# A change to a kernel

A Trainium2 kernel in raw Bass. Each change is traced through the code before it is run; then its result is given, and at the end why.

## The kernel

This version passes the check below.

~~~python
import concourse.bass as bass
from concourse import mybir
from contextlib import ExitStack
def build_deep_fm(nc, dense, sparse, table, w1x, w2t, b2c, fwc, wlx, out):
    fp32 = mybir.dt.float32
    i32 = mybir.dt.int32
    ALU = mybir.AluOpType
    ACT = mybir.ActivationFunctionType
    AX = mybir.AxisListType
    P = 128
    B, DS = dense.shape
    F = sparse.shape[1]
    CATS = table.shape[0] // F
    W = table.shape[1]
    E = W - 1
    H1 = w1x.shape[1]
    H2 = w2t.shape[1]
    HC = H1 // P
    TILES = B // P
    X = w1x.shape[0]
    LAG = 4
    ctx = ExitStack()
    with ctx:
        def sb(name, shape, dt=fp32):
            return ctx.enter_context(nc.sbuf_tensor(name, shape, dt))
        def pb(name, shape):
            return ctx.enter_context(nc.psum_tensor(name, shape, fp32))
        def sem(name):
            return ctx.enter_context(nc.semaphore(name))
        idx_raw = sb("idx_raw", [P, TILES * F], i32)
        idx_low = sb("idx_low", [P, TILES * F], i32)
        idx_wrap = sb("idx_wrap", [P, TILES * F], i32)
        idx_clip = sb("idx_clip", [P, TILES * F], i32)
        field_base = sb("field_base", [P, TILES, F], i32)
        row_idx = sb("row_idx", [P, TILES * F], i32)
        idx_now = [sb(f"idx_now{k}", [P, F], i32) for k in range(LAG)]
        rows = [sb(f"rows{k}", [P, F * W]) for k in range(LAG)]
        squares = sb("squares", [P, LAG, F * E])
        sum_sq = sb("sum_sq", [P, LAG, E])
        sum_emb = sb("sum_emb", [P, LAG, W])
        half_sq = sb("half_sq", [P, LAG, E])
        dense_sb = sb("dense_sb", [P, TILES * DS])
        x = sb("x", [P, LAG, P])
        xT = sb("xT", [X, LAG, P])
        h1 = sb("h1", [P, LAG, HC * P])
        h2 = sb("h2", [P, LAG, P])
        y = sb("y", [P, TILES])
        ident = sb("ident", [P, P])
        w1_sb = sb("w1_sb", [X, H1])
        w2_sb = sb("w2_sb", [P, HC, H2])
        b2_sb = sb("b2_sb", [H2, 1])
        fw_sb = sb("fw_sb", [H2, 1])
        wl_sb = sb("wl_sb", [X, 1])
        xT_ps = [pb(f"xT_ps{i}", [P, P]) for i in range(2)]
        h1_ps = [pb(f"h1_ps{i}", [P, HC * P]) for i in range(2)]
        h2_ps = [pb(f"h2_ps{i}", [H2, P]) for i in range(2)]
        y_ps = [pb(f"y_ps{i}", [P, 1]) for i in range(2)]
        idx_in = sem("idx_in")
        dense_in = sem("dense_in")
        weights_in = sem("weights_in")
        base_made = sem("base_made")
        ident_made = sem("ident_made")
        idx_step = sem("idx_step")
        idx_set = sem("idx_set")
        gathered = [sem(f"gathered{k}") for k in range(LAG)]
        squared = sem("squared")
        reduced = sem("reduced")
        x_fixed = sem("x_fixed")
        pooled_half = sem("pooled_half")
        x_made = sem("x_made")
        xT_done = sem("xT_done")
        xT_copied = sem("xT_copied")
        h1_done = sem("h1_done")
        h1_made = sem("h1_made")
        h2_done = sem("h2_done")
        h2_made = sem("h2_made")
        y_done = sem("y_done")
        y_made = sem("y_made")
        stored = sem("stored")
        block = ctx.enter_context(nc.Block())
        @block.sync
        def _(sp):
            sp.dma_start(idx_raw[:, :], sparse.rearrange("(p t) f -> p (t f)", p=P)).then_inc(idx_in, 16)
            sp.dma_start(dense_sb[:, :], dense.rearrange("(p t) d -> p (t d)", p=P)).then_inc(dense_in, 16)
            sp.dma_start(w1_sb[:, :], w1x).then_inc(weights_in, 16)
            sp.dma_start(w2_sb[:, :, :], w2t.rearrange("(c p) n -> p c n", p=P)).then_inc(weights_in, 16)
            sp.dma_start(b2_sb[:, :], b2c).then_inc(weights_in, 16)
            sp.dma_start(fw_sb[:, :], fwc).then_inc(weights_in, 16)
            sp.dma_start(wl_sb[:, :], wlx).then_inc(weights_in, 16)
            sp.wait_ge(y_made, TILES)
            sp.dma_start(out.rearrange("(p t) o -> p (t o)", p=P), y[:, :]).then_inc(stored, 16)
            sp.wait_ge(stored, 16)
        @block.gpsimd
        def _(pool):
            pool.iota(field_base[:, :, :], pattern=[[0, TILES], [CATS, F]], base=0,
                      channel_multiplier=0).then_inc(base_made, 1)
            pool.memset(ident[:, :], 0.0).then_inc(ident_made, 1)
            pool.wait_ge(ident_made, 1)
            pool.affine_select(out=ident[:, :], in_=ident[:, :], compare_op=ALU.not_equal, fill=1.0,
                               base=0, pattern=[[-1, P]], channel_multiplier=1).then_inc(ident_made, 1)
            with pool.Fori(0, TILES // LAG) as g:
                for k in range(LAG):
                    pool.wait_ge(idx_set, g * LAG + (k + 1))
                    pool.nop(nofuse=True)
                    for f in range(F):
                        pool.indirect_dma_start(
                            out=rows[k][:, f * W:(f + 1) * W], out_offset=None,
                            in_=table[:, :],
                            in_offset=bass.IndirectOffsetOnAxis(ap=idx_now[k][:, f:f + 1], axis=0),
                        ).then_inc(gathered[k], 16)
        @block.vector
        def _(dve):
            dve.wait_ge(idx_in, 16)
            nc.vector.tensor_scalar(idx_low[:, :], idx_raw[:, :], CATS - 1, None, ALU.min).then_inc(idx_step, 1)
            dve.wait_ge(idx_step, 1)
            nc.vector.tensor_scalar(idx_wrap[:, :], idx_low[:, :], 0, CATS, ALU.is_lt, ALU.mult).then_inc(idx_step, 1)
            dve.wait_ge(idx_step, 2)
            nc.vector.tensor_tensor(idx_clip[:, :], idx_low[:, :], idx_wrap[:, :], ALU.add).then_inc(idx_step, 1)
            dve.wait_ge(idx_step, 3)
            dve.wait_ge(base_made, 1)
            nc.vector.scalar_tensor_tensor(
                row_idx[:, :], idx_clip[:, :], 0, field_base[:, :, :].rearrange("p t f -> p (t f)"),
                ALU.max, ALU.add).then_inc(idx_step, 1)
            dve.wait_ge(idx_step, 4)
            for k in range(LAG):
                nc.vector.tensor_copy(idx_now[k][:, :], row_idx[:, k * F:(k + 1) * F]).then_inc(idx_set, 1)
            dve.wait_ge(dense_in, 16)
            nc.vector.memset(x[:, :, :], 1.0).then_inc(x_fixed, 1)
            def tile(g, k, set_next=True):
                t = g * LAG + k
                dve.wait_ge(gathered[k], (g + 1) * (16 * F))
                nc.vector.tensor_reduce(
                    sum_emb[:, k, :], rows[k][:, :].rearrange("p (f w) -> p w f", w=W),
                    AX.X, ALU.add).then_inc(reduced, 1)
                dve.wait_ge(squared, t + 1)
                nc.vector.tensor_reduce(
                    sum_sq[:, k, :], squares[:, k, :].rearrange("p (f e) -> p e f", e=E),
                    AX.X, ALU.add).then_inc(reduced, 1)
                dve.wait_ge(reduced, 2 * t + 2)
                if set_next:
                    nc.vector.tensor_copy(idx_now[k][:, :],
                                          row_idx[:, bass.ds((t + LAG) * F, F)]).then_inc(idx_set, 1)
                nc.vector.tensor_copy(x[:, k, E:W], sum_emb[:, k, E:W])
                nc.vector.tensor_copy(x[:, k, W:W + DS], dense_sb[:, bass.ds(t * DS, DS)])
                nc.vector.scalar_tensor_tensor(half_sq[:, k, :], sum_emb[:, k, 0:E], 0.5, sum_emb[:, k, 0:E],
                                               ALU.mult, ALU.mult).then_inc(pooled_half, 1)
                dve.wait_ge(pooled_half, t + 1)
                nc.vector.scalar_tensor_tensor(x[:, k, 0:E], sum_sq[:, k, :], -0.5, half_sq[:, k, :],
                                               ALU.mult, ALU.add).then_inc(x_made, 1)
                dve.wait_ge(xT_done, t + 1)
                nc.vector.tensor_copy(xT[:, k, :], xT_ps[k % 2][0:X, :]).then_inc(xT_copied, 1)
            with dve.Fori(0, TILES // LAG - 1) as g:
                for k in range(LAG):
                    tile(g, k)
            for k in range(LAG):
                tile(TILES // LAG - 1, k, set_next=False)
        @block.scalar
        def _(act):
            act.wait_ge(weights_in, 16 * 5)
            def tile(g, k):
                t = g * LAG + k
                act.wait_ge(gathered[k], (g + 1) * (16 * F))
                nc.scalar.activation(
                    squares[:, k, :].rearrange("p (f e) -> p f e", e=E),
                    rows[k][:, :].rearrange("p (f w) -> p f w", w=W)[:, :, 0:E],
                    ACT.Square).then_inc(squared, 1)
                act.wait_ge(h1_done, t + 1)
                nc.scalar.activation(h1[:, k, :], h1_ps[k % 2][:, :], ACT.Relu).then_inc(h1_made, 1)
                act.wait_ge(h2_done, t + 1)
                nc.scalar.activation(h2[:, k, :], h2_ps[k % 2][:, :], ACT.Relu, bias=b2_sb[:, 0:1]).then_inc(h2_made, 1)
                act.wait_ge(y_done, t + 1)
                nc.scalar.activation(y[:, bass.ds(t, 1)], y_ps[k % 2][:, :], ACT.Sigmoid).then_inc(y_made, 1)
            with act.Fori(0, TILES // LAG) as g:
                for k in range(LAG):
                    tile(g, k)
        @block.tensor
        def _(pe):
            pe.wait_ge(ident_made, 2)
            pe.wait_ge(weights_in, 16 * 5)
            def tile(g, k):
                t = g * LAG + k
                pe.wait_ge(x_fixed, 1)
                pe.wait_ge(x_made, t + 1)
                nc.tensor.transpose(xT_ps[k % 2][:, :], x[:, k, :], ident[:, :]).then_inc(xT_done, 1)
                pe.wait_ge(xT_copied, t + 1)
                for c in range(HC):
                    last = nc.tensor.matmul(h1_ps[k % 2][:, c * P:(c + 1) * P], w1_sb[:, c * P:(c + 1) * P],
                                            xT[:, k, :], start=True, stop=True)
                last.then_inc(h1_done, 1)
                pe.wait_ge(h1_made, t + 1)
                for c in range(HC):
                    last = nc.tensor.matmul(h2_ps[k % 2][:, :], w2_sb[:, c, :], h1[:, k, c * P:(c + 1) * P],
                                            start=(c == 0), stop=(c == HC - 1))
                last.then_inc(h2_done, 1)
                nc.tensor.matmul(y_ps[k % 2][:, :], xT[:, k, :], wl_sb[:, :], start=True, stop=False)
                pe.wait_ge(h2_made, t + 1)
                nc.tensor.matmul(y_ps[k % 2][:, :], h2[:, k, :], fw_sb[:, :], start=False, stop=True).then_inc(y_done, 1)
            with pe.Fori(0, TILES // LAG) as g:
                for k in range(LAG):
                    tile(g, k)
def kernel(r_ds_input, r_sp_input, L0_rec_emb_tables, L0_rec_lin_tables, L0_rec_lin_w, L0_rec_lin_b,
           L0_rec_w1, L0_rec_b1, L0_rec_w2, L0_rec_b2, L0_rec_fw, L0_rec_fb):
    import numpy as np
    import concourse.bacc as bacc
    from concourse.bass_utils import run_bass_kernel_spmd
    ds, sp, emb, lin, lin_w, lin_b, w1, b1, w2, b2, fw, fb = (np.asarray(a) for a in (
        r_ds_input, r_sp_input, L0_rec_emb_tables, L0_rec_lin_tables, L0_rec_lin_w, L0_rec_lin_b,
        L0_rec_w1, L0_rec_b1, L0_rec_w2, L0_rec_b2, L0_rec_fw, L0_rec_fb))
    F, C, E = emb.shape
    H1, H2 = w1.shape[0], w2.shape[0]
    zero = np.zeros((1, H1), w1.dtype)
    one = np.ones((1, 1), w1.dtype)
    arrays = {
        "dense": ds,
        "sparse": sp,
        "table": np.concatenate([emb, lin], axis=2).reshape(F * C, E + 1),
        "w1x": np.concatenate([w1.T[:E], zero, w1.T[E:], b1.reshape(1, H1), zero], axis=0),
        "w2t": np.ascontiguousarray(w2.T),
        "b2c": b2.reshape(H2, 1),
        "fwc": fw.reshape(H2, 1),
        "wlx": np.concatenate([zero.reshape(H1, 1)[:E], one, lin_w.T, lin_b.reshape(1, 1), fb.reshape(1, 1)], axis=0),
    }
    nc = bacc.Bacc("TRN2", target_bir_lowering=False, num_devices=1)
    aps = [nc.dram_tensor(n, a.shape, mybir.dt.from_np(a.dtype), kind="ExternalInput").ap()
           for n, a in arrays.items()]
    out = nc.dram_tensor("out", (ds.shape[0], 1), mybir.dt.float32, kind="ExternalOutput").ap()
    build_deep_fm(nc, *aps, out)
    return run_bass_kernel_spmd(nc, [arrays], core_ids=[0]).results[0]["out"]
~~~

## The check

Each version is built for the chip and then run in the instruction-level simulator with its race detector on. The run must end, and the outputs must be finite and agree with the reference within bounds. A version can fail by a data race, a semaphore race, a deadlock, NaN or inf, wrong values, a read of memory that it has not written, or a refusal by the build. The simulator fills memory that was never written with NaN and refuses most reads of bytes that still belong to an earlier tile.

## Change 1, to the kernel above

~~~diff
--- before.py
+++ after.py
@@ -1,8 +1,9 @@
 import concourse.bass as bass
 from concourse import mybir
 from contextlib import ExitStack
-def build_deep_fm(nc, dense, sparse, table, w1x, w2t, b2c, fwc, wlx, out):
+def build_deep_fm(nc, dense, sparse, cols, table, tabs, w1x, w2t, b2c, fwc, wlx, out):
     fp32 = mybir.dt.float32
+    bf16 = mybir.dt.bfloat16
     i32 = mybir.dt.int32
     ALU = mybir.AluOpType
     ACT = mybir.ActivationFunctionType
@@ -18,55 +19,129 @@
     HC = H1 // P
     TILES = B // P
     X = w1x.shape[0]
-    LAG = 4
+    MMF = tabs.shape[0]
+    GF = F - MMF
+    TW = tabs.shape[2]
+    J = P // E
+    HIS = TW // W
+    CHUNKS = HIS // J
+    TB = 4
+    BLOCKS = TILES // TB
+    N = TB * P
+    LO_BITS = 7
+    J_BITS = 2
+    GROUP = 5
+    GROUPS = CHUNKS // GROUP
+    SUB, HI = range(2)
+    assert J == 1 << J_BITS and P == 1 << LO_BITS and CHUNKS % GROUP == 0 and MMF == 4
+    codes_dram = nc.dram_tensor("codes_dram", (2, MMF * TILES, P), bf16).ap()
     ctx = ExitStack()
     with ctx:
         def sb(name, shape, dt=fp32):
             return ctx.enter_context(nc.sbuf_tensor(name, shape, dt))
-        def pb(name, shape):
-            return ctx.enter_context(nc.psum_tensor(name, shape, fp32))
+        def pb(name, shape, dt=fp32):
+            return ctx.enter_context(nc.psum_tensor(name, shape, dt))
         def sem(name):
             return ctx.enter_context(nc.semaphore(name))
         idx_raw = sb("idx_raw", [P, TILES * F], i32)
         idx_low = sb("idx_low", [P, TILES * F], i32)
         idx_wrap = sb("idx_wrap", [P, TILES * F], i32)
-        idx_clip = sb("idx_clip", [P, TILES * F], i32)
         field_base = sb("field_base", [P, TILES, F], i32)
         row_idx = sb("row_idx", [P, TILES * F], i32)
-        idx_now = [sb(f"idx_now{k}", [P, F], i32) for k in range(LAG)]
-        rows = [sb(f"rows{k}", [P, F * W]) for k in range(LAG)]
-        squares = sb("squares", [P, LAG, F * E])
-        sum_sq = sb("sum_sq", [P, LAG, E])
-        sum_emb = sb("sum_emb", [P, LAG, W])
-        half_sq = sb("half_sq", [P, LAG, E])
+        idx_now = [sb(f"idx_now{k}", [P, GF], i32) for k in range(TB)]
+        rows = [sb(f"rows{k}", [P, GF * W]) for k in range(TB)]
+        squares = sb("squares", [P, GF * E])
+        g_sum = sb("g_sum", [P, TB, W])
+        g_sq = sb("g_sq", [P, TB, E])
+        CR = MMF * TILES
+        col_raw = sb("col_raw", [CR, P], i32)
+        col_low = sb("col_low", [CR, P], i32)
+        col_wrap = sb("col_wrap", [CR, P], i32)
+        col_clip = sb("col_clip", [CR, P], i32)
+        col_bits = sb("col_bits", [CR, 2, P], i32)
+        col_code = sb("col_code", [CR, 2, P], bf16)
+        codes = [sb(f"codes{n}", [P, 2, N], bf16) for n in range(MMF)]
+        mm_clip = sb("mm_clip", [P, MMF, TILES], i32)
+        lo_i = sb("lo_i", [P, MMF * TILES], i32)
+        chunk_i = sb("chunk_i", [P, MMF * TILES], i32)
+        lo_of = sb("lo_of", [P, MMF * TILES])
+        chunk_of = sb("chunk_of", [P, MMF * TILES])
+        column_i = sb("column_i", [P, P], i32)
+        column = sb("column", [P, P], bf16)
+        ident_bf = sb("ident_bf", [P, P], bf16)
+        whereT = sb("whereT", [P, 2, N], bf16)
+        part_i = sb("part_i", [P, 1], i32)
+        sub_i = sb("sub_i", [P, 1], i32)
+        part_id = sb("part_id", [P, 1])
+        sub_id = sb("sub_id", [P, 1])
+        stage = [sb(f"stage{k}", [P, TW]) for k in range(2)]
+        part = [[sb(f"part{s}_{n}", [P, TW], bf16) for n in range(MMF)] for s in range(3)]
+        gates = sb("gates", [P, CHUNKS + 1, N], bf16)
+        picked_emb = sb("picked_emb", [P, N])
+        picked_lin = sb("picked_lin", [HIS, N])
+        picked_sq = sb("picked_sq", [P, N])
+        emb_acc = sb("emb_acc", [P, N])
+        lin_acc = sb("lin_acc", [HIS, N])
+        sq_acc = sb("sq_acc", [P, N])
         dense_sb = sb("dense_sb", [P, TILES * DS])
-        x = sb("x", [P, LAG, P])
-        xT = sb("xT", [X, LAG, P])
-        h1 = sb("h1", [P, LAG, HC * P])
-        h2 = sb("h2", [P, LAG, P])
+        sum_all = sb("sum_all", [P, TB, W])
+        sq_all = sb("sq_all", [P, TB, E])
+        half_sq = sb("half_sq", [P, TB, E])
+        x = sb("x", [P, TB, P])
+        xT = sb("xT", [X, N])
+        h1 = sb("h1", [P, HC, N])
+        h2 = sb("h2", [P, N])
         y = sb("y", [P, TILES])
         ident = sb("ident", [P, P])
+        fold = sb("fold", [P, E])
+        ones = sb("ones", [P, 1])
         w1_sb = sb("w1_sb", [X, H1])
         w2_sb = sb("w2_sb", [P, HC, H2])
         b2_sb = sb("b2_sb", [H2, 1])
         fw_sb = sb("fw_sb", [H2, 1])
         wl_sb = sb("wl_sb", [X, 1])
-        xT_ps = [pb(f"xT_ps{i}", [P, P]) for i in range(2)]
-        h1_ps = [pb(f"h1_ps{i}", [P, HC * P]) for i in range(2)]
-        h2_ps = [pb(f"h2_ps{i}", [H2, P]) for i in range(2)]
-        y_ps = [pb(f"y_ps{i}", [P, 1]) for i in range(2)]
+        cand = [pb(f"cand{k}", [P, N]) for k in range(2)]
+        lin_cand = pb("lin_cand", [P, N])
+        where = [pb(f"where{k}", [P, 2 * N], bf16) for k in range(2)]
+        small_ps = pb("small_ps", [P, N])
+        xh_ps = pb("xh_ps", [P, N])
+        h1_ps = [pb("h1_ps0", [P, N]), small_ps]
+        sum_ps = small_ps[:, 0:TB * W].rearrange("p (i w) -> p i w", w=W)
+        sq_ps = small_ps[:, TB * W:TB * (W + E)].rearrange("p (i e) -> p i e", e=E)
+        y_ps = small_ps[:, TB * (W + E):TB * (W + E + 1)]
         idx_in = sem("idx_in")
+        cols_in = sem("cols_in")
         dense_in = sem("dense_in")
         weights_in = sem("weights_in")
+        stage_in = [sem(f"stage_in{k}") for k in range(2)]
+        codes_out = sem("codes_out")
+        codes_in = [sem(f"codes_in{n}") for n in range(MMF)]
         base_made = sem("base_made")
         ident_made = sem("ident_made")
         idx_step = sem("idx_step")
+        col_step = sem("col_step")
+        id_step = sem("id_step")
         idx_set = sem("idx_set")
-        gathered = [sem(f"gathered{k}") for k in range(LAG)]
+        consts_made = sem("consts_made")
+        part0_made = sem("part0_made")
+        rest1_made = sem("rest1_made")
+        part1_made = sem("part1_made")
+        part2_made = sem("part2_made")
+        gathered = [sem(f"gathered{k}") for k in range(TB)]
         squared = sem("squared")
         reduced = sem("reduced")
-        x_fixed = sem("x_fixed")
-        pooled_half = sem("pooled_half")
+        mm_step = sem("mm_step")
+        whereT_made = sem("whereT_made")
+        where_made = sem("where_made")
+        gates_made = sem("gates_made")
+        gates_free = sem("gates_free")
+        emb_picked = sem("emb_picked")
+        cand_free = sem("cand_free")
+        picked_squared = sem("picked_squared")
+        summed = sem("summed")
+        folded = sem("folded")
+        totals = sem("totals")
+        half_made = sem("half_made")
         x_made = sem("x_made")
         xT_done = sem("xT_done")
         xT_copied = sem("xT_copied")
@@ -81,28 +156,43 @@
         @block.sync
         def _(sp):
             sp.dma_start(idx_raw[:, :], sparse.rearrange("(p t) f -> p (t f)", p=P)).then_inc(idx_in, 16)
+            sp.dma_start(col_raw[:, :], cols).then_inc(cols_in, 16)
             sp.dma_start(dense_sb[:, :], dense.rearrange("(p t) d -> p (t d)", p=P)).then_inc(dense_in, 16)
+            sp.wait_ge(col_step, 8)
+            sp.dma_start(codes_dram.rearrange("q r p -> r q p"), col_code[:, :, :]).then_inc(codes_out, 16)
+            sp.wait_ge(codes_out, 16)
+            def load_codes(b, n):
+                src = codes_dram[:, bass.ds(b * TB + n * TILES, TB), :].rearrange("q t p -> q (t p)")
+                sp.dma_start(codes[n][:, :, :], src.unsqueeze(0).broadcast_to([P, 2, N])).then_inc(codes_in[n], 16)
+            for n in range(MMF):
+                load_codes(0, n)
             sp.dma_start(w1_sb[:, :], w1x).then_inc(weights_in, 16)
             sp.dma_start(w2_sb[:, :, :], w2t.rearrange("(c p) n -> p c n", p=P)).then_inc(weights_in, 16)
             sp.dma_start(b2_sb[:, :], b2c).then_inc(weights_in, 16)
             sp.dma_start(fw_sb[:, :], fwc).then_inc(weights_in, 16)
             sp.dma_start(wl_sb[:, :], wlx).then_inc(weights_in, 16)
-            sp.wait_ge(y_made, TILES)
+            with sp.Fori(1, BLOCKS) as b:
+                for n in range(MMF):
+                    sp.wait_ge(cand_free, b * MMF + (n - MMF + 3))
+                    load_codes(b, n)
+            sp.wait_ge(y_made, BLOCKS)
             sp.dma_start(out.rearrange("(p t) o -> p (t o)", p=P), y[:, :]).then_inc(stored, 16)
             sp.wait_ge(stored, 16)
         @block.gpsimd
         def _(pool):
             pool.iota(field_base[:, :, :], pattern=[[0, TILES], [CATS, F]], base=0,
                       channel_multiplier=0).then_inc(base_made, 1)
+            pool.iota(part_i[:, :], pattern=[[0, 1]], base=0, channel_multiplier=1).then_inc(base_made, 1)
+            pool.iota(column_i[:, :], pattern=[[1, P]], base=0, channel_multiplier=0).then_inc(base_made, 1)
             pool.memset(ident[:, :], 0.0).then_inc(ident_made, 1)
             pool.wait_ge(ident_made, 1)
             pool.affine_select(out=ident[:, :], in_=ident[:, :], compare_op=ALU.not_equal, fill=1.0,
                                base=0, pattern=[[-1, P]], channel_multiplier=1).then_inc(ident_made, 1)
-            with pool.Fori(0, TILES // LAG) as g:
-                for k in range(LAG):
-                    pool.wait_ge(idx_set, g * LAG + (k + 1))
+            with pool.Fori(0, BLOCKS) as b:
+                for k in range(TB):
+                    pool.wait_ge(idx_set, b * TB + (k + 1))
                     pool.nop(nofuse=True)
-                    for f in range(F):
+                    for f in range(GF):
                         pool.indirect_dma_start(
                             out=rows[k][:, f * W:(f + 1) * W], out_offset=None,
                             in_=table[:, :],
@@ -115,89 +205,277 @@
             dve.wait_ge(idx_step, 1)
             nc.vector.tensor_scalar(idx_wrap[:, :], idx_low[:, :], 0, CATS, ALU.is_lt, ALU.mult).then_inc(idx_step, 1)
             dve.wait_ge(idx_step, 2)
-            nc.vector.tensor_tensor(idx_clip[:, :], idx_low[:, :], idx_wrap[:, :], ALU.add).then_inc(idx_step, 1)
+            nc.vector.tensor_tensor(idx_wrap[:, :], idx_low[:, :], idx_wrap[:, :], ALU.add).then_inc(idx_step, 1)
             dve.wait_ge(idx_step, 3)
-            dve.wait_ge(base_made, 1)
+            dve.wait_ge(base_made, 3)
             nc.vector.scalar_tensor_tensor(
-                row_idx[:, :], idx_clip[:, :], 0, field_base[:, :, :].rearrange("p t f -> p (t f)"),
+                row_idx[:, :], idx_wrap[:, :], 0, field_base[:, :, :].rearrange("p t f -> p (t f)"),
                 ALU.max, ALU.add).then_inc(idx_step, 1)
             dve.wait_ge(idx_step, 4)
-            for k in range(LAG):
-                nc.vector.tensor_copy(idx_now[k][:, :], row_idx[:, k * F:(k + 1) * F]).then_inc(idx_set, 1)
-            dve.wait_ge(dense_in, 16)
-            nc.vector.memset(x[:, :, :], 1.0).then_inc(x_fixed, 1)
-            def tile(g, k, set_next=True):
-                t = g * LAG + k
-                dve.wait_ge(gathered[k], (g + 1) * (16 * F))
+            for k in range(TB):
+                nc.vector.tensor_copy(idx_now[k][:, :], row_idx[:, k * F + MMF:(k + 1) * F]).then_inc(idx_set, 1)
+            dve.wait_ge(cols_in, 16)
+            nc.vector.tensor_scalar(col_low[:, :], col_raw[:, :], CATS - 1, None, ALU.min).then_inc(col_step, 1)
+            dve.wait_ge(col_step, 1)
+            nc.vector.tensor_scalar(col_wrap[:, :], col_low[:, :], 0, CATS, ALU.is_lt, ALU.mult).then_inc(col_step, 1)
+            dve.wait_ge(col_step, 2)
+            nc.vector.tensor_tensor(col_wrap[:, :], col_low[:, :], col_wrap[:, :], ALU.add).then_inc(col_step, 1)
+            dve.wait_ge(col_step, 3)
+            nc.vector.tensor_scalar(col_clip[:, :], col_wrap[:, :], 0, None, ALU.max).then_inc(col_step, 1)
+            dve.wait_ge(col_step, 4)
+            nc.vector.tensor_scalar(col_bits[:, SUB, :], col_clip[:, :], LO_BITS, J - 1,
+                                    ALU.arith_shift_right, ALU.bitwise_and).then_inc(col_step, 1)
+            nc.vector.tensor_scalar(col_bits[:, HI, :], col_clip[:, :], LO_BITS, None,
+                                    ALU.arith_shift_right).then_inc(col_step, 1)
+            dve.wait_ge(col_step, 6)
+            for q in (SUB, HI):
+                nc.vector.tensor_copy(col_code[:, q, :], col_bits[:, q, :]).then_inc(col_step, 1)
+            nc.vector.tensor_scalar(mm_clip[:, :, :], idx_wrap[:, :].rearrange("p (t f) -> p f t", f=F)[:, 0:MMF, :],
+                                    0, None, ALU.max).then_inc(mm_step, 1)
+            dve.wait_ge(mm_step, 1)
+            mm_flat = mm_clip[:, :, :].rearrange("p n t -> p (n t)")
+            nc.vector.tensor_scalar(lo_i[:, :], mm_flat, P - 1, None, ALU.bitwise_and).then_inc(mm_step, 1)
+            nc.vector.tensor_scalar(chunk_i[:, :], mm_flat, LO_BITS + J_BITS, None,
+                                    ALU.arith_shift_right).then_inc(mm_step, 1)
+            dve.wait_ge(mm_step, 3)
+            nc.vector.tensor_copy(lo_of[:, :], lo_i[:, :]).then_inc(mm_step, 1)
+            nc.vector.tensor_scalar(chunk_of[:, :], chunk_i[:, :], 1, None, ALU.add).then_inc(mm_step, 1)
+            nc.vector.tensor_copy(column[:, :], column_i[:, :]).then_inc(mm_step, 1)
+            dve.wait_ge(ident_made, 2)
+            nc.vector.tensor_copy(ident_bf[:, :], ident[:, :]).then_inc(consts_made, 1)
+            nc.vector.tensor_scalar(sub_i[:, :], part_i[:, :], E.bit_length() - 1, None,
+                                    ALU.arith_shift_right).then_inc(id_step, 1)
+            nc.vector.tensor_copy(part_id[:, :], part_i[:, :]).then_inc(consts_made, 1)
+            dve.wait_ge(id_step, 1)
+            nc.vector.tensor_copy(sub_id[:, :], sub_i[:, :]).then_inc(consts_made, 1)
+            nc.vector.tensor_reduce(fold[:, :], ident[:, :].rearrange("p (j e) -> p e j", j=J), AX.X,
+                                    ALU.add).then_inc(consts_made, 1)
+            nc.vector.memset(ones[:, :], 1.0).then_inc(consts_made, 1)
+            nc.vector.memset(x[:, :, :], 1.0).then_inc(consts_made, 1)
+            nc.vector.memset(picked_sq[:, 0:1], 0.0).then_inc(cand_free, 2)
+            nc.vector.memset(picked_sq[:, 1:2], 0.0).then_inc(gates_free, GROUPS)
+            def rest1(n):
+                dve.wait_ge(part0_made, n + 1)
+                nc.vector.tensor_tensor(stage[n % 2][:, :], stage[n % 2][:, :], part[0][n][:, :],
+                                        ALU.subtract).then_inc(rest1_made, 1)
+            def rest2(n):
+                dve.wait_ge(part1_made, n + 1)
+                nc.vector.tensor_tensor(part[2][n][:, :], stage[n % 2][:, :], part[1][n][:, :],
+                                        ALU.subtract).then_inc(part2_made, 1)
+            def make_whereT(b, n):
+                for i in range(TB):
+                    at = bass.ds(b * TB + (n * TILES + i), 1)
+                    last = nc.vector.tensor_scalar(whereT[:, n % 2, i * P:(i + 1) * P], column[:, :],
+                                                   lo_of[:, at], chunk_of[:, at], ALU.is_equal, ALU.mult)
+                last.then_inc(whereT_made, 1)
+            def make_gates(b, n):
+                j = b * MMF + n
+                dve.wait_ge(where_made, j + 1)
+                for g in range(GROUPS):
+                    dve.wait_ge(gates_free, j * GROUPS + (g + 1))
+                    for c in range(g * GROUP, (g + 1) * GROUP):
+                        last = nc.vector.tensor_scalar(gates[:, c, :], where[n % 2][:, 0:N], float(c + 1), None,
+                                                       ALU.is_equal)
+                    if g == GROUPS - 1:
+                        last = nc.vector.tensor_scalar(gates[:, CHUNKS, :], where[n % 2][:, 0:N], 0.0, None, ALU.is_gt)
+                    last.then_inc(gates_made, 1)
+            ADDS = 3 * (MMF - 1)
+            def pick(b, n):
+                j = b * MMF + n
+                dve.wait_ge(gates_free, (j + 2) * GROUPS)
+                dve.wait_ge(codes_in[n], (b + 1) * 16)
+                if n > 1:
+                    dve.wait_ge(summed, b * ADDS + 3 * (n - 1))
+                emb, lin = (emb_acc, lin_acc) if n == 0 else (picked_emb, picked_lin)
+                nc.vector.scalar_tensor_tensor(emb[:, :], codes[n][:, SUB, :], sub_id[:, 0:1], cand[n % 2][:, :],
+                                               ALU.is_equal, ALU.mult).then_inc(emb_picked, 1)
+                nc.vector.scalar_tensor_tensor(lin[:, :], codes[n][0:HIS, HI, :], part_id[0:HIS, 0:1],
+                                               lin_cand[0:HIS, :], ALU.is_equal, ALU.mult).then_inc(cand_free, 1)
+                if n > 0:
+                    dve.wait_ge(emb_picked, j + 1)
+                    if n == 1:
+                        dve.wait_ge(picked_squared, j)
+                    nc.vector.tensor_tensor(emb_acc[:, :], emb_acc[:, :], picked_emb[:, :],
+                                            ALU.add).then_inc(summed, 1)
+                    dve.wait_ge(cand_free, j + 3)
+                    nc.vector.tensor_tensor(lin_acc[:, :], lin_acc[:, :], picked_lin[:, :],
+                                            ALU.add).then_inc(summed, 1)
+            def add_squares(b, n):
+                if n > 0:
+                    dve.wait_ge(picked_squared, b * MMF + (n + 1))
+                    nc.vector.tensor_tensor(sq_acc[:, :], sq_acc[:, :], picked_sq[:, :],
+                                            ALU.add).then_inc(summed, 1)
+            def sum_tile(b, k, set_next):
+                t = b * TB + k
+                dve.wait_ge(gathered[k], (b + 1) * (16 * GF))
                 nc.vector.tensor_reduce(
-                    sum_emb[:, k, :], rows[k][:, :].rearrange("p (f w) -> p w f", w=W),
+                    g_sum[:, k, :], rows[k][:, :].rearrange("p (f w) -> p w f", w=W),
                     AX.X, ALU.add).then_inc(reduced, 1)
                 dve.wait_ge(squared, t + 1)
                 nc.vector.tensor_reduce(
-                    sum_sq[:, k, :], squares[:, k, :].rearrange("p (f e) -> p e f", e=E),
+                    g_sq[:, k, :], squares[:, :].rearrange("p (f e) -> p e f", e=E),
                     AX.X, ALU.add).then_inc(reduced, 1)
-                dve.wait_ge(reduced, 2 * t + 2)
                 if set_next:
+                    dve.wait_ge(reduced, 2 * t + 2)
                     nc.vector.tensor_copy(idx_now[k][:, :],
-                                          row_idx[:, bass.ds((t + LAG) * F, F)]).then_inc(idx_set, 1)
-                nc.vector.tensor_copy(x[:, k, E:W], sum_emb[:, k, E:W])
-                nc.vector.tensor_copy(x[:, k, W:W + DS], dense_sb[:, bass.ds(t * DS, DS)])
-                nc.vector.scalar_tensor_tensor(half_sq[:, k, :], sum_emb[:, k, 0:E], 0.5, sum_emb[:, k, 0:E],
-                                               ALU.mult, ALU.mult).then_inc(pooled_half, 1)
-                dve.wait_ge(pooled_half, t + 1)
-                nc.vector.scalar_tensor_tensor(x[:, k, 0:E], sum_sq[:, k, :], -0.5, half_sq[:, k, :],
+                                          row_idx[:, bass.ds((t + TB) * F + MMF, GF)]).then_inc(idx_set, 1)
+            def pool_block(b):
+                dve.wait_ge(folded, b + 1)
+                dve.wait_ge(reduced, (b + 1) * (2 * TB))
+                nc.vector.tensor_tensor(sum_all[:, :, :], g_sum[:, :, :], sum_ps, ALU.add).then_inc(totals, 1)
+                nc.vector.tensor_tensor(sq_all[:, :, :], g_sq[:, :, :], sq_ps, ALU.add).then_inc(totals, 1)
+                dve.wait_ge(totals, 2 * b + 2)
+                nc.vector.scalar_tensor_tensor(half_sq[:, :, :], sum_all[:, :, 0:E], 0.5, sum_all[:, :, 0:E],
+                                               ALU.mult, ALU.mult).then_inc(half_made, 1)
+                nc.vector.tensor_copy(x[:, :, E:W], sum_all[:, :, E:W])
+                nc.vector.tensor_copy(x[:, :, W:W + DS], dense_sb[:, bass.ds(b * (TB * DS), TB * DS)]
+                                      .rearrange("p (i d) -> p i d", d=DS))
+                dve.wait_ge(half_made, b + 1)
+                nc.vector.scalar_tensor_tensor(x[:, :, 0:E], sq_all[:, :, :], -0.5, half_sq[:, :, :],
                                                ALU.mult, ALU.add).then_inc(x_made, 1)
-                dve.wait_ge(xT_done, t + 1)
-                nc.vector.tensor_copy(xT[:, k, :], xT_ps[k % 2][0:X, :]).then_inc(xT_copied, 1)
-            with dve.Fori(0, TILES // LAG - 1) as g:
-                for k in range(LAG):
-                    tile(g, k)
-            for k in range(LAG):
-                tile(TILES // LAG - 1, k, set_next=False)
+                dve.wait_ge(xT_done, b + 1)
+                nc.vector.tensor_copy(xT[:, :], xh_ps[0:X, :]).then_inc(xT_copied, 1)
+            dve.wait_ge(mm_step, 6)
+            for n in (0, 1):
+                make_whereT(0, n)
+            for n in (0, 1):
+                rest1(n)
+            for n in (0, 1):
+                rest2(n)
+            make_gates(0, 0)
+            for n in (2, 3):
+                rest1(n)
+            for n in (2, 3):
+                rest2(n)
+            dve.wait_ge(dense_in, 16)
+            def body(b, last):
+                for n in range(MMF):
+                    if n + 2 < MMF:
+                        make_whereT(b, n + 2)
+                    elif not last:
+                        make_whereT(b + 1, n + 2 - MMF)
+                    if n + 1 < MMF:
+                        make_gates(b, n + 1)
+                    elif not last:
+                        make_gates(b + 1, 0)
+                    pick(b, n)
+                    sum_tile(b, n, not last)
+                    add_squares(b, n)
+                pool_block(b)
+            with dve.Fori(0, BLOCKS - 1) as b:
+                body(b, False)
+            body(BLOCKS - 1, True)
         @block.scalar
         def _(act):
+            def load_table(n):
+                act.dma_start(stage[n % 2][:, :], tabs[n, :, :]).then_inc(stage_in[n % 2], 16)
+            def part0(n):
+                act.wait_ge(stage_in[n % 2], 16 * (n // 2 + 1))
+                nc.scalar.copy(part[0][n][:, :], stage[n % 2][:, :]).then_inc(part0_made, 1)
+            def part1(n):
+                act.wait_ge(rest1_made, n + 1)
+                nc.scalar.copy(part[1][n][:, :], stage[n % 2][:, :]).then_inc(part1_made, 1)
+            for n in (0, 1):
+                load_table(n)
+            for n in (0, 1):
+                part0(n)
+            for n in (0, 1):
+                part1(n)
+            for n in (2, 3):
+                act.wait_ge(part2_made, n - 1)
+                load_table(n)
+            for n in (2, 3):
+                part0(n)
+            for n in (2, 3):
+                part1(n)
             act.wait_ge(weights_in, 16 * 5)
-            def tile(g, k):
-                t = g * LAG + k
-                act.wait_ge(gathered[k], (g + 1) * (16 * F))
-                nc.scalar.activation(
-                    squares[:, k, :].rearrange("p (f e) -> p f e", e=E),
-                    rows[k][:, :].rearrange("p (f w) -> p f w", w=W)[:, :, 0:E],
-                    ACT.Square).then_inc(squared, 1)
-                act.wait_ge(h1_done, t + 1)
-                nc.scalar.activation(h1[:, k, :], h1_ps[k % 2][:, :], ACT.Relu).then_inc(h1_made, 1)
-                act.wait_ge(h2_done, t + 1)
-                nc.scalar.activation(h2[:, k, :], h2_ps[k % 2][:, :], ACT.Relu, bias=b2_sb[:, 0:1]).then_inc(h2_made, 1)
-                act.wait_ge(y_done, t + 1)
-                nc.scalar.activation(y[:, bass.ds(t, 1)], y_ps[k % 2][:, :], ACT.Sigmoid).then_inc(y_made, 1)
-            with act.Fori(0, TILES // LAG) as g:
-                for k in range(LAG):
-                    tile(g, k)
+            with act.Fori(0, BLOCKS) as b:
+                for n in range(MMF):
+                    act.wait_ge(emb_picked, b * MMF + (n + 1))
+                    src, dst = (emb_acc, sq_acc) if n == 0 else (picked_emb, picked_sq)
+                    nc.scalar.activation(dst[:, :], src[:, :], ACT.Square).then_inc(picked_squared, 1)
+                    act.wait_ge(gathered[n], (b + 1) * (16 * GF))
+                    nc.scalar.activation(
+                        squares[:, :].rearrange("p (f e) -> p f e", e=E),
+                        rows[n][:, :].rearrange("p (f w) -> p f w", w=W)[:, :, 0:E],
+                        ACT.Square).then_inc(squared, 1)
+                for c in range(HC):
+                    act.wait_ge(h1_done, b * HC + (c + 1))
+                    nc.scalar.activation(h1[:, c, :], h1_ps[c][:, :], ACT.Relu).then_inc(h1_made, 1)
+                act.wait_ge(h2_done, b + 1)
+                nc.scalar.activation(h2[:, :], xh_ps[:, :], ACT.Relu, bias=b2_sb[:, 0:1]).then_inc(h2_made, 1)
+                act.wait_ge(y_done, b + 1)
+                nc.scalar.activation(y[:, bass.ds(b * TB, TB)], y_ps, ACT.Sigmoid).then_inc(y_made, 1)
         @block.tensor
         def _(pe):
+            def turn_where(b, n):
+                pe.wait_ge(whereT_made, b * MMF + (n + 1))
+                for i in range(TB):
+                    last = nc.tensor.transpose(where[n % 2][:, i * P:(i + 1) * P],
+                                               whereT[:, n % 2, i * P:(i + 1) * P], ident_bf[:, :])
+                last.then_inc(where_made, 1)
+            def look_up(b, n, last_field=False):
+                j = b * MMF + n
+                pe.wait_ge(cand_free, j + 1)
+                for g in range(GROUPS):
+                    pe.wait_ge(gates_made, j * GROUPS + (g + 1))
+                    for c in range(g * GROUP, (g + 1) * GROUP):
+                        for s in range(3):
+                            last = nc.tensor.matmul(cand[n % 2][:, :], part[s][n][:, c * P:(c + 1) * P],
+                                                    gates[:, c, :], start=(c == 0 and s == 0),
+                                                    stop=(c == CHUNKS - 1 and s == 2))
+                    if g < GROUPS - 1:
+                        last.then_inc(gates_free, 1)
+                    if g == 0 and not last_field:
+                        turn_where(b + (n + 1) // MMF, (n + 1) % MMF)
+                pe.wait_ge(cand_free, j + 2)
+                for s in range(3):
+                    last = nc.tensor.matmul(lin_cand[0:HIS, :], part[s][n][:, CHUNKS * P:CHUNKS * P + HIS],
+                                            gates[:, CHUNKS, :], start=(s == 0), stop=(s == 2))
+                last.then_inc(gates_free, 1)
+            def mlp(b):
+                pe.wait_ge(summed, (b + 1) * (3 * (MMF - 1)))
+                for i in range(TB):
+                    t = slice(i * P, (i + 1) * P)
+                    nc.tensor.matmul(sum_ps[:, i, 0:E], emb_acc[:, t], fold[:, :], start=True, stop=True)
+                    nc.tensor.matmul(sum_ps[:, i, E:W], lin_acc[:, t], ones[0:HIS, :], start=True, stop=True)
+                    last = nc.tensor.matmul(sq_ps[:, i, :], sq_acc[:, t], fold[:, :], start=True, stop=True)
+                last.then_inc(folded, 1)
+                pe.wait_ge(x_made, b + 1)
+                for i in range(TB):
+                    last = nc.tensor.transpose(xh_ps[:, i * P:(i + 1) * P], x[:, i, :], ident[:, :])
+                last.then_inc(xT_done, 1)
+                pe.wait_ge(xT_copied, b + 1)
+                for c in range(HC):
+                    nc.tensor.matmul(h1_ps[c][:, :], w1_sb[:, c * P:(c + 1) * P], xT[:, :],
+                                     start=True, stop=True).then_inc(h1_done, 1)
+                for c in range(HC):
+                    pe.wait_ge(h1_made, b * HC + (c + 1))
+                    last = nc.tensor.matmul(xh_ps[:, :], w2_sb[:, c, :], h1[:, c, :],
+                                            start=(c == 0), stop=(c == HC - 1))
+                last.then_inc(h2_done, 1)
+                pe.wait_ge(h2_made, b + 1)
+                for i in range(TB):
+                    t = slice(i * P, (i + 1) * P)
+                    nc.tensor.matmul(y_ps[:, i:i + 1], xT[:, t], wl_sb[:, :], start=True, stop=False)
+                    last = nc.tensor.matmul(y_ps[:, i:i + 1], h2[:, t], fw_sb[:, :], start=False, stop=True)
+                last.then_inc(y_done, 1)
+            pe.wait_ge(consts_made, 1)
+            turn_where(0, 0)
+            pe.wait_ge(part2_made, 2)
+            look_up(0, 0)
             pe.wait_ge(ident_made, 2)
             pe.wait_ge(weights_in, 16 * 5)
-            def tile(g, k):
-                t = g * LAG + k
-                pe.wait_ge(x_fixed, 1)
-                pe.wait_ge(x_made, t + 1)
-                nc.tensor.transpose(xT_ps[k % 2][:, :], x[:, k, :], ident[:, :]).then_inc(xT_done, 1)
-                pe.wait_ge(xT_copied, t + 1)
-                for c in range(HC):
-                    last = nc.tensor.matmul(h1_ps[k % 2][:, c * P:(c + 1) * P], w1_sb[:, c * P:(c + 1) * P],
-                                            xT[:, k, :], start=True, stop=True)
-                last.then_inc(h1_done, 1)
-                pe.wait_ge(h1_made, t + 1)
-                for c in range(HC):
-                    last = nc.tensor.matmul(h2_ps[k % 2][:, :], w2_sb[:, c, :], h1[:, k, c * P:(c + 1) * P],
-                                            start=(c == 0), stop=(c == HC - 1))
-                last.then_inc(h2_done, 1)
-                nc.tensor.matmul(y_ps[k % 2][:, :], xT[:, k, :], wl_sb[:, :], start=True, stop=False)
-                pe.wait_ge(h2_made, t + 1)
-                nc.tensor.matmul(y_ps[k % 2][:, :], h2[:, k, :], fw_sb[:, :], start=False, stop=True).then_inc(y_done, 1)
-            with pe.Fori(0, TILES // LAG) as g:
-                for k in range(LAG):
-                    tile(g, k)
+            pe.wait_ge(consts_made, 6)
+            pe.wait_ge(part2_made, MMF)
+            with pe.Fori(0, BLOCKS - 1) as b:
+                for n in range(1, MMF):
+                    look_up(b, n)
+                look_up(b + 1, 0)
+                mlp(b)
+            for n in range(1, MMF):
+                look_up(BLOCKS - 1, n, last_field=(n == MMF - 1))
+            mlp(BLOCKS - 1)
 def kernel(r_ds_input, r_sp_input, L0_rec_emb_tables, L0_rec_lin_tables, L0_rec_lin_w, L0_rec_lin_b,
            L0_rec_w1, L0_rec_b1, L0_rec_w2, L0_rec_b2, L0_rec_fw, L0_rec_fb):
     import numpy as np
@@ -206,14 +484,22 @@
     ds, sp, emb, lin, lin_w, lin_b, w1, b1, w2, b2, fw, fb = (np.asarray(a) for a in (
         r_ds_input, r_sp_input, L0_rec_emb_tables, L0_rec_lin_tables, L0_rec_lin_w, L0_rec_lin_b,
         L0_rec_w1, L0_rec_b1, L0_rec_w2, L0_rec_b2, L0_rec_fw, L0_rec_fb))
+    B = sp.shape[0]
     F, C, E = emb.shape
     H1, H2 = w1.shape[0], w2.shape[0]
+    P, M = 128, 4
+    HIS = -(-C // (4 * P)) * 4
     zero = np.zeros((1, H1), w1.dtype)
     one = np.ones((1, 1), w1.dtype)
+    def by_lo(a):
+        a = np.concatenate([a, np.zeros((M, HIS * P - C, a.shape[2]), a.dtype)], axis=1)
+        return a.reshape(M, HIS, P, a.shape[2]).transpose(0, 2, 1, 3).reshape(M, P, HIS * a.shape[2])
     arrays = {
         "dense": ds,
         "sparse": sp,
+        "cols": np.ascontiguousarray(sp[:, :M].reshape(P, B // P, M).transpose(2, 1, 0)).reshape(M * (B // P), P),
         "table": np.concatenate([emb, lin], axis=2).reshape(F * C, E + 1),
+        "tabs": np.concatenate([by_lo(emb[:M]), by_lo(lin[:M])], axis=2),
         "w1x": np.concatenate([w1.T[:E], zero, w1.T[E:], b1.reshape(1, H1), zero], axis=0),
         "w2t": np.ascontiguousarray(w2.T),
         "b2c": b2.reshape(H2, 1),
~~~

### Trace

1. Diff in order.
- Signature and constants: `cols`, `tabs`, `bf16`, `TB = 4`, `N = 512`, `J = 4` (so E = 32, W = 33), `GROUP = 5`, DRAM `codes_dram`.
- SBUF: idx_clip goes; idx_now and rows shrink to GF fields; new col_*, codes, lo_of, chunk_of, whereT, stage, part, gates, picked_*, *_acc.
- PSUM: cand x2, lin_cand, where x2, small_ps, xh_ps, h1_ps0, with views sum_ps, sq_ps, y_ps and h1_ps[1] inside small_ps.
- Semaphores: x_fixed and pooled_half go; cand_free, gates_free and others arrive.
- SP: column codes through DRAM, prefetch loop. Pool: two more iotas, GF gathers.
- DVE, ACT, PE: one-hot lookup for four fields, block MLP. Host: `cols`, `tabs`, `by_lo`.

2. PSUM space. cand 2, lin_cand 1, where 2 (1024 bf16 = 2048 B each), small_ps, xh_ps, h1_ps0: eight 2 KiB banks, exactly the eight that the Trainium skill gives. The views use 4*(33+32+1) = 264 of 512 columns. Bank count closes.

3. SBUF. Dimensions are not printed; with a plausible 10000 categories (HIS 80, CHUNKS 20, TW 2640) part takes 63360 B, stage 21120, gates 21504, and a full plausible sum is near 185 KiB against about 208. No total can be fixed; nothing shows an overflow. `h1_ps` has two entries, so HC must be at most 2; H1 is not printed.

4. Lookup arithmetic. Index = hi*128+lo; `by_lo` gives [lo, hi*E+e]. whereT[sample, column] = (column==lo)*(chunk+1), chunk = idx>>9. Transposed, `gates[:, c, :]` is 1 where the value is c+1. The matmul with `part[s][n][:, c*P:(c+1)*P]` gives cand[(j,e), sample], and the compare of (idx>>7)&3 with part>>5 picks j. lin_cand starts at CHUNKS*128 = HIS*32, the lin block. Codes up to 127 are exact in bf16. Row n*TILES+t of `cols` matches the `b * TB + n * TILES` slice. Three bf16 parts keep about 24 bits. Values agree.

5. Setup chains on DVE. A same-engine read after write needs a semaphore, the Trainium skill says. col chain: waits 1, 2, 3, 4, 6 precede each dependent read; SP waits 8. mm chain: waits 1, 3, 6. id_step 1 precedes sub_id. idx_wrap rewritten in place, same elements, after idx_step 2, read after 3. base_made 3 covers part_i and column_i. Every link is present.

6. Table split. ACT part0 waits stage_in; rest1 waits part0_made; part1 waits rest1_made; rest2 waits part1_made; load 2 waits part2_made 1, load 3 waits 2. The stage reload cannot overtake its readers. PE waits part2_made 2, then 4, which carries part0 and part1 transitively.

7. gates. Does DVE overwrite a gate that PE still reads? Initial GROUPS (4); lookup j-1 group g raises it to j*4+g+1, exactly make_gates(j, g)'s wait. j=0: 1..4 met by the memset. j=1, g=3: 8, reached only after the lin matmul, so gate CHUNKS is also free. The DVE increment precedes any PE increment because PE needs gates_made first. Last j has no later make_gates. Count exact.

8. cand and lin_cand. Initial 2, +1 per pick. look_up(j) waits j+1: picks to j-2 done, the last user of cand[j%2]. lin waits j+2: pick j-1 done. j=0: 1 and 2, both met. pick(j) waits (j+2)*GROUPS, look_up(j) wholly complete. PE and DVE then sit in different banks.

9. where and whereT. turn_where(j+1) runs after gates_made j*4+1, so make_gates(j-1), the last reader of that bank, is finished. make_whereT(j+2) overwrites the slot read by turn_where(j), whose where_made j+1 DVE met inside make_gates(j). The bf16 transposes have unit step and even runs, so pairs land right. Free of overlap.

10. Accumulators, block b. n=1: add waits emb_picked j+1 and picked_squared j = 4b+1, so ACT has read emb_acc. n=2 waits summed 9b+3, n=3 waits 9b+6: these cover emb_acc, lin_acc, sq_acc and the picked buffers. cand_free j+3 covers lin picks. picked_emb is rewritten only after add_squares met picked_squared. Next block's emb_acc write follows pool_block's folded wait. The two memset columns of picked_sq precede the pick that releases ACT.

11. small_ps with four uses. folded releases DVE's reads; xT_copied follows them, then h1 chunk 1 overwrites; h1_made and h2_made precede y matmuls. Does the next fold collide with ACT's y read? The fold waits summed 9(b+2), which needs picked_squared of the next block, which ACT issues after its sigmoid on a strict FIFO. Closed by `pe.wait_ge(summed, ...)`. has_written: each start clears the bank, yet every sum is one matmul, and each y pair runs start then accumulate with no start between. Nothing is lost.

12. xh_ps: transposes, DVE copy, xT_copied, h2 matmuls, ACT, h2_made, then next block. xT is rewritten after xT_done b+1, behind the previous y matmuls. x is rewritten after DVE met xT_done b.

13. Removed x_fixed wait: PE now waits consts_made 6. squares is one buffer: ACT's next write waits emb_picked of the next field, after DVE's reduce. rows are regathered only after idx_set, behind reduced and squared.

14. Codes prefetch: b=1, n=0 waits 3, which is pick(0,0); last trip waits (BLOCKS-2)*4+6, pick(BLOCKS-2,3). The DRAM reads follow codes_out 16. Closed.

15. Deadlock. PE order is lookups 1..3, look_up(b+1,0), mlp(b). look_up(b+1,0) needs make_gates(b+1,0) and pick(b,3), both before pool_block on DVE; its turn_where(b+1,1) needs the whereT from body n=3. pool_block then waits folded, which PE reaches. ACT's squares precede h1. The last block skips the next-block work on both sides. No cycle.

16. Operand legality. VectorE takes at most one PSUM input in each instruction; GpSimd touches none. `then_inc(cand_free, 2)` and `then_inc(gates_free, GROUPS)` step a compute semaphore by more than 1, while the Trainium skill's overview speaks of 1; whether the builder objects is not shown. `lo_of[:, at]` is a register-held scalar address, likewise not shown refused.

17. Weighing: no ordering fault found. The riskiest access is the shared small_ps bank, closed by the summed wait of step 11; the remaining doubt is a builder refusal in step 16. Forecast: a pass.

Verdict before the run: it passes the check (chance of passing: 82 in 100).

### Result

The version passed the check.

## Why change 1 passed

A near version failed with a data race:

~~~text
PsumBankConflict: PSUM bank conflict (core 0): PE WRITE(where) and the earlier DVE READ(where) both use PSUM bank 3, partitions 0-31, and nothing orders them: the earlier instruction is DVE instruction #60 and engine PE is only synchronized with DVE instructions through #48.
Prior Instruction I-501 : DVE TensorScalarPtr out=[dt.bfloat16@gates_set+8192:[[13312, 128], [1, 512]]] in=[dt.bfloat16@where_set:[[1024, 128], [1, 512]], 17] op0=AluOpType.is_equal reverse0=False op1=AluOpType.bypass reverse1=False apply_transpose=False is_tensor_scalar_addr=False is_scalar_tensor_tensor=False is_tensor_tensor_scan=False negate_second_output=False 
[cut]
~~~

From that version to this one (the hunks that bear on the fault; 2 others are left out):

~~~diff
--- before.py
+++ after.py
@@ -103,8 +103,8 @@
         cand = [pb(f"cand{k}", [P, N]) for k in range(2)]
         lin_cand = pb("lin_cand", [P, N])
-        where = pb("where", [P, 2, N], bf16)
+        where = [pb(f"where{k}", [P, 2 * N], bf16) for k in range(2)]
         small_ps = pb("small_ps", [P, N])
         xh_ps = pb("xh_ps", [P, N])
-        h1_ps = [pb(f"h1_ps{c}", [P, N]) for c in range(HC)]
+        h1_ps = [pb("h1_ps0", [P, N]), small_ps]
         sum_ps = small_ps[:, 0:TB * W].rearrange("p (i w) -> p i w", w=W)
         sq_ps = small_ps[:, TB * W:TB * (W + E)].rearrange("p (i e) -> p i e", e=E)
@@ -275,8 +275,8 @@
                     dve.wait_ge(gates_free, j * GROUPS + (g + 1))
                     for c in range(g * GROUP, (g + 1) * GROUP):
-                        last = nc.vector.tensor_scalar(gates[:, c, :], where[:, n % 2, :], float(c + 1), None,
+                        last = nc.vector.tensor_scalar(gates[:, c, :], where[n % 2][:, 0:N], float(c + 1), None,
                                                        ALU.is_equal)
                     if g == GROUPS - 1:
-                        last = nc.vector.tensor_scalar(gates[:, CHUNKS, :], where[:, n % 2, :], 0.0, None, ALU.is_gt)
+                        last = nc.vector.tensor_scalar(gates[:, CHUNKS, :], where[n % 2][:, 0:N], 0.0, None, ALU.is_gt)
                     last.then_inc(gates_made, 1)
             ADDS = 3 * (MMF - 1)
@@ -412,5 +412,5 @@
                 pe.wait_ge(whereT_made, b * MMF + (n + 1))
                 for i in range(TB):
-                    last = nc.tensor.transpose(where[:, n % 2, i * P:(i + 1) * P],
+                    last = nc.tensor.transpose(where[n % 2][:, i * P:(i + 1) * P],
                                                whereT[:, n % 2, i * P:(i + 1) * P], ident_bf[:, :])
                 last.then_inc(where_made, 1)
~~~

The easiest place to break is `where`. Inside `look_up(j)`, once group 0 has its gates, PE runs `turn_where` for field j+1 while DVE is still making the later gates of field j from `where[n % 2]`. No semaphore orders those reads against that write. What keeps it legal is `where = [pb(f"where{k}", [P, 2 * N], bf16) for k in range(2)]`: each tensor is 1024 bf16, or 2048 B, a whole bank, so the two engines use different banks. Reuse of the same bank two fields later is ordered by the `gates_made` wait.

The near version declared `pb("where", [P, 2, N], bf16)`, also 2048 B, so both halves lay in one bank. Its message names PE WRITE(where) against DVE READ(where), bank 3, partitions 0-31. PE is synchronized with DVE only through #48, and the reader is #60. Likely #48 is the last gate of group 0 and #60 the gate c=16, 12 instructions later, if the printed offset 8192 counts elements of 512-wide rows.

The rule, two engines on one bank and quadrant even at disjoint columns, comes from the Trainium skill's PSUM page and from the message. The bank for the second tensor comes from h1_ps: its second entry is now small_ps, whose uses the `folded`, `xT_copied`, `h1_made` and `summed` waits order.

The trace in hindsight. The forecast was right. Step 9 decided it, with step 2's bank sizes: it places the two halves in separate banks and finds the last reader of the reused one.

Step 7 is false in "Initial GROUPS (4)", "j*4+g+1", "1..4" and "j=1, g=3: 8": the message's gates row of 13312 elements is 26 × 512, so CHUNKS is 25, GROUPS is 5, and the general wait is j*5+g+1, the waits of j=0 are 1 to 5, and the last group of j=1 is g=4, waiting for 10. Step 9's "gates_made j*4+1" is j*5+1. Both rest on step 3's guess "CHUNKS 20"; with 25, TW is 3300, part takes 79200 B, stage 26400 and gates 26624, so step 3's figures for these three are together 26240 B too low. The ordering arguments survive.

The build and run settle the space doubt of step 3 and step 16's builder doubts; the chip is not run.

To carry over. When one engine fills half of a double-buffered PSUM tensor while another reads the other half, check that each half fills its own 2 KiB bank, since disjoint columns of one bank still conflict.
